# A change to a kernel

A Trainium2 kernel in Tile. Each change is traced through the code before it is run; then its result is given, and at the end why.

## The inputs

From the reference program:

~~~python
kernel_name = 'mk_seq_preln_d2_jaxref_r8_1dcbd8'
~~~

The reference program's inputs, by name, type and shape:

~~~text
L0_attn_x: float32 [8, 256, 128]
L0_attn_Wq: float32 [6, 128, 128]
L0_attn_Wk: float32 [6, 128, 128]
L0_attn_bq: float32 [6, 128]
L0_attn_bk: float32 [6, 128]
L0_attn_ln1_w: float32 [6, 128]
L0_attn_ln1_b: float32 [6, 128]
L0_attn_ln2_w: float32 [6, 128]
L0_attn_ln2_b: float32 [6, 128]
L0_attn_ln3_w: float32 [6, 128]
L0_attn_ln3_b: float32 [6, 128]
L0_attn_W1: float32 [6, 512, 128]
L0_attn_b1: float32 [6, 512]
L0_attn_W2: float32 [6, 128, 512]
L0_attn_b2: float32 [6, 128]
L0_ffn_router_DE: float32 [128, 8]
L0_ffn_w1_eDF: float32 [8, 128, 352]
L0_ffn_w3_eDF: float32 [8, 128, 352]
L0_ffn_w2_eFD: float32 [8, 352, 128]
L0_ffn_ws1_DF: float32 [128, 352]
L0_ffn_ws3_DF: float32 [128, 352]
L0_ffn_ws2_FD: float32 [352, 128]
L1_attn_ln_g: float32 [128]
L1_attn_ln_b: float32 [128]
L1_attn_in_proj_w: float32 [512, 128]
L1_attn_conv_w: float32 [256, 4]
L1_attn_conv_b: float32 [256]
L1_attn_x_proj_w: float32 [40, 256]
L1_attn_dt_proj_w: float32 [256, 8]
L1_attn_dt_proj_b: float32 [256]
L1_attn_A_log: float32 [256, 16]
L1_attn_D: float32 [256]
L1_attn_out_proj_w: float32 [128, 256]
L1_attn_res_scale: float32 []
L1_ffn_wqkv: float32 [2, 128, 1536]
L1_ffn_q_scale: float32 [2, 64]
L1_ffn_k_scale: float32 [2, 64]
L1_ffn_wo: float32 [2, 512, 128]
L1_ffn_ln_g: float32 [2, 128]
L1_ffn_ln_b: float32 [2, 128]
L1_ffn_w1: float32 [2, 128, 682]
L1_ffn_b1: float32 [2, 682]
L1_ffn_w2: float32 [2, 341, 128]
L1_ffn_b2: float32 [2, 128]
~~~

## The kernel

This version passes the check below. Parts that the changes do not touch are left out, as marked.

~~~python
from contextlib import ExitStack
import numpy as np
import concourse.bass as bass
import concourse.tile as tile
from concourse import mybir
from concourse._compat import with_exitstack
from concourse.masks import make_identity
F32 = mybir.dt.float32
BF16 = mybir.dt.bfloat16
I32 = mybir.dt.int32
AF = mybir.ActivationFunctionType
ALU = mybir.AluOpType
AX = mybir.AxisListType
PSUM = bass.MemoryType.PSUM
P = 128
NB = 8
T = 256
NC = T // P
# ... lines 19 to 26 left out
DEPTH1, HEADS1, DH1, WIN = 2, 8, 64, 64
INNER = HEADS1 * DH1
# ... lines 29 to 41 left out
def model_kernel(ctx: ExitStack, tc: tile.TileContext, A: dict, out: bass.AP):
    nc = tc.nc
    const = ctx.enter_context(tc.tile_pool(name="const", bufs=1))
    state = ctx.enter_context(tc.tile_pool(name="state", bufs=1))
    small = ctx.enter_context(tc.tile_pool(name="small", bufs=4))
# ... lines 47 to 83 left out
    wmoe = s_moe.enter_context(tc.tile_pool(name="wmoe", bufs=1, side="right"))
# ... lines 85 to 143 left out
    with ExitStack() as s0:
        wts = s0.enter_context(tc.tile_pool(name="wts", bufs=2))
        c0 = s0.enter_context(tc.tile_pool(name="c0", bufs=1))
        hp = s0.enter_context(tc.tile_pool(name="hp", bufs=2))
        wk = s0.enter_context(tc.tile_pool(name="wk", bufs=2))
        ep = s0.enter_context(tc.tile_pool(name="ep", bufs=4))
        mo = s0.enter_context(tc.tile_pool(name="mo", bufs=2))
        dgp = s0.enter_context(tc.tile_pool(name="dgp", bufs=4))
        ps_s = s0.enter_context(tc.tile_pool(name="ps_s", bufs=6, space=PSUM))
        ps_m = s0.enter_context(tc.tile_pool(name="ps_m", bufs=2, space=PSUM))
# ... lines 154 to 179 left out
        slots = {}
# ... lines 181 to 208 left out
        def plan(n, l, b):
# ... lines 210 to 213 left out
            def f_transpose():
                v["w"] = ws[l]
                v["h"] = hs[b]
                pt = ps_m.tile([P, NC, P], F32, name="pt", tag="m")
# ... lines 218 to 223 left out
            def f_qk():
                wa = v["w"][0]
                pqk = ps_m.tile([P, 2, T], F32, name="pqk", tag="m")
# ... lines 227 to 250 left out
            def s_matmul(k):
                ss = [ps_s.tile([P, 2, T], F32, name="s", tag="s") for g in range(4)]
# ... lines 253 to 286 left out
            def mix(c, part):
                if part == 0:
                    v["pacc", c] = ps_m.tile([P, T], F32, name="pacc", tag="m")
# ... lines 290 to 313 left out
            def r_transpose():
                pnw = ps_m.tile([P, NC, T], F32, name="pnw", tag="m")
# ... lines 316 to 325 left out
            def r_mix():
                psa = ps_m.tile([P, NC, P], F32, name="psa", tag="m")
# ... lines 328 to 354 left out
            def r_transpose2():
                pt = ps_m.tile([P, NC, P], F32, name="pt2", tag="m")
# ... lines 357 to 365 left out
            def r_ff1(half):
                if half == 0:
                    v["r"] = wk.tile([P, 4, T], F32, name="r", tag="r")
                pf = ps_m.tile([P, 2, T], F32, name="pf", tag="m")
# ... lines 370 to 381 left out
            def r_ff2():
                po = ps_m.tile([P, NC, P], F32, name="po", tag="m")
# ... lines 384 to 442 left out
        def sm(shape, name, bufs=2, dtype=F32):
            return mo.tile(shape, dtype, name=name, tag=name, bufs=bufs)
        def bank():
            return ps_s.tile([P, 2, T], F32, name="pe", tag="s").rearrange("p a t -> p (a t)")
        def small_bank():
            return ps_m.tile([P, 2, T], F32, name="pk", tag="m").rearrange("p a t -> p (a t)")
# ... lines 449 to 516 left out
                nc.vector.tensor_copy(v["at"], pl)
# ... lines 518 to 647 left out
                nc.tensor.matmul(v["py"], w2[:fn, NE, k, :], v["m", k][:fn], start=(k == 0), stop=(k == 2))
# ... lines 649 to 694 left out
    wlate = ctx.enter_context(tc.tile_pool(name="wlate", bufs=1))
# ... lines 696 to 708 left out
    qks = late("qks", [P, DEPTH1 * 2 * DH1], A["qks"].partition_broadcast(P))
    rot = late("rot", [P, 2, NC, 2, DH1], A["rot"])
# ... lines 711 to 713 left out
    with ExitStack() as s2:
        c2 = s2.enter_context(tc.tile_pool(name="c2", bufs=1))
        wk = s2.enter_context(tc.tile_pool(name="swk", bufs=2))
        ps_d = s2.enter_context(tc.tile_pool(name="ps_d", bufs=1, space=PSUM))
        ps_u = s2.enter_context(tc.tile_pool(name="ps_u", bufs=2, space=PSUM))
        ps_y = s2.enter_context(tc.tile_pool(name="ps_ym", bufs=1, space=PSUM))
        ps_m = s2.enter_context(tc.tile_pool(name="ps_mm", bufs=1, space=PSUM))
# ... lines 721 to 730 left out
        slots = {}
        def at(slot, order, fn):
            slots.setdefault(slot, []).append((order, len(slots[slot]) if slot in slots else 0, fn))
        def state_space(p, t0):
# ... lines 735 to 737 left out
            def bank():
                if p == 0:
                    return ps_u.tile([P, 2, T2], F32, name="pm", tag="u")[:, 0, :]
                return ps_m.tile([P, T2], F32, name="pm", tag="m")
# ... lines 742 to 888 left out
            def scan(n):
                da = das[(NU * p + n) % len(das)].rearrange("p h k t -> p (h k t)")
                pu = v["pu", n]
                nc.vector.tensor_tensor(pu, pu, v["bc", 0].unsqueeze(1).to_broadcast([P, 2, T2]), ALU.mult)
                h = wk.tile([P, 2, T2], F32, name="h", tag="h", bufs=3)
                nc.vector.tensor_tensor_scan(
                    h.rearrange("p h t -> p (h t)"), da, pu.rearrange("p h t -> p (h t)"), 0.0, ALU.mult, ALU.add
                )
                v["h", n] = h
            def weigh(n):
                hc = wk.tile([P, 2, T2], F32, name="hc", tag="hc", bufs=4)
                nc.gpsimd.tensor_tensor(hc, v["h", n], v["bc", 1].unsqueeze(1).to_broadcast([P, 2, T2]), ALU.mult)
                v["hc", n] = hc
            def skip(f):
                v["py", f] = ps_y.tile([P, T2], F32, name="py", tag="y")
                nc.tensor.matmul(v["py", f], dgd[:, f, :], v["xc"][:, f, :], start=True, stop=False)
            def sums(n):
                for k in range(4):
                    f, g, j = where(n + k // 2, k % 2)
                    nc.tensor.matmul(
                        v["py", f][32 * g : 32 * g + 32, :], ysel[:, j, :], v["hc", n + k // 2][:, k % 2, :],
                        start=False, stop=(j == 3),
                    )
            def gated(f):
                if f == 0:
                    v["y"] = wk.tile([P, 2, T2], F32, name="y", tag="y")
                nc.vector.tensor_tensor(v["y"][:, f, :], v["py", f], v["zs"][:, f, :], ALU.mult)
            def project():
                v["pp"] = bank()
                for c in range(4):
                    for f in range(2):
                        nc.tensor.matmul(
                            v["pp"][:, c * P : (c + 1) * P], v["y"][:, f, c * P : (c + 1) * P], outp[:, f, :],
                            start=(f == 0), stop=(f == 1),
                        )
            def residual():
                pp = v["pp"].rearrange("p (k n d) -> p k n d", k=2, n=NC)
                for k in range(2):
                    x = xs[2 * p + k]
                    nc.vector.scalar_tensor_tensor(x, pp[:, k], resc, x, ALU.mult, ALU.add)
            steps_ = [
                (-28, 6, collect), (-25, 5, pick), (-24, 5, stats), (-23, 5, scale), (-23, 6, again),
                (-22, 5, scale_again), (-22, 6, norm), (-21, 4, turn), (-20, 5, turned), (-20, 6, keep, 0), (-19, 6, keep, 1),
                (-9, 4, steps, 0), (-8, 5, parts, 0), (-8, 6, steps, 1), (-7, 5, parts, 1), (-7, 6, decay),
                (-7, 6, rows, 0), (-6, 4, rows_out, 0), (-6, 6, rows, 1), (-5, 4, rows_out, 1),
                (-6, 5, square, 0), (-6, 6, square, 1), (-6, 6, factor, 0), (-5, 5, square, 2), (-5, 6, factor, 1),
                (-5, 6, square, 3), (-4, 5, factor, 2), (-4, 6, factor, 3), (-4, 7, sum_), (-3, 4, times),
                (2, 2, skip, 0), (NU // 2 + 2, 6, skip, 1),
                (NU // 2 + 2, 4, gated, 0), (NU + 2, 4, gated, 1), (NU + 3, 3, project), (NU + 4, 4, residual),
            ]
            if p == 0:
                steps_ += [
                    (-19, 4, conv, 0), (-19, 5, silu, "pc", 0), (-18, 4, conv, 1), (-18, 5, silu, "pc", 1),
                    (-17, 4, gates, 0), (-17, 5, silu, "pz", 0), (-17, 6, gates, 1), (-17, 7, silu, "pz", 1), (-16, 4, exp_table),
                ]
            else:
                steps_ += [
                    (-19, 4, conv, 0), (-18, 5, raw, "pc", 0), (-17, 4, conv, 1), (-16, 5, raw, "pc", 1),
                    (-15, 4, gates, 0), (-14, 5, raw, "pz", 0), (-12, 6, gates, 1), (-11, 5, raw, "pz", 1),
                    (-10, 5, silu, "pc", 0), (-10, 5, silu, "pc", 1), (-10, 5, silu, "pz", 0), (-10, 5, silu, "pz", 1),
                    (-10, 5, exp_table),
                ]
            for n in range(NU):
                steps_ += [
                    (n - 2, 0, spread_dt, n, 0), (n - 1, 0, spread_u, n, 0),
                    (n - 2, 1, spread_dt, n, 1), (n - 1, 1, spread_u, n, 1),
                    (n - 2, 2, decays, n), (n, 2, scan, n), (n, 3, weigh, n),
                ]
                if n % 2 == 1:
                    steps_.append((n + 2, 3, sums, n - 1))
            for slot, order, fn, *args in steps_:
                at(t0 + slot, order, lambda fn=fn, args=args: fn(*args))
        for p in range(NB // 2):
            state_space(p, NU * p)
        for k, (t, src) in enumerate(late_loads):
            at(4 + k, 9, lambda t=t, src=src: nc.sync.dma_start(t, src))
        with tc.manual_schedule():
            for slot in sorted(slots):
                for _, _, fn in sorted(slots[slot], key=lambda x: x[:2]):
                    fn()
    with ExitStack() as s3:
        c3 = s3.enter_context(tc.tile_pool(name="c3", bufs=1))
        wk = s3.enter_context(tc.tile_pool(name="lwk", bufs=2))
        ps_s = s3.enter_context(tc.tile_pool(name="ps_sl", bufs=3, space=PSUM))
        ps_m = s3.enter_context(tc.tile_pool(name="ps_ml", bufs=5, space=PSUM))
        tabs = []
        lift = c3.tile([P, 1], F32, name="lift", tag="lift")
        nc.vector.memset(lift, 10.0 * LN2)
        H2 = DH1 // 2
        HF = P // 2
        qk4 = qks.rearrange("p (l a d) -> p l a d", l=DEPTH1, a=2)
        for l in range(DEPTH1):
            tb = c3.tile([P, 2, NC, 2, DH1], F32, name=f"tab{l}", tag=f"tab{l}")
            for c in range(NC):
                nc.vector.tensor_tensor(tb[:, 0, c], rot[:, 0, c], qk4[:, l], ALU.mult)
                nc.vector.tensor_tensor(tb[:, 1, c, :, 0:H2], rot[:, 1, c, :, 0:H2], qk4[:, l, :, H2:], ALU.mult)
                nc.vector.tensor_tensor(tb[:, 1, c, :, H2:], rot[:, 1, c, :, H2:], qk4[:, l, :, 0:H2], ALU.mult)
            tabs.append(tb)
        maskb = c3.tile([P, NC, 4, P], BF16, name="maskb", tag="maskb")
        nc.vector.tensor_copy(maskb, mask1.unsqueeze(2).to_broadcast([P, NC, 4, P]))
        identb = c3.tile([P, P], BF16, name="identb", tag="identb")
        nc.vector.tensor_copy(identb, ident)
        ys = []
        for b in range(NB):
            y = c3.tile([P, T + 1], F32, name=f"y{b}", tag=f"y{b}")
            nc.gpsimd.memset(y[HF:P, 0:1], 0.0)
            ys.append(y)
        SLOTS = 16
        slots = {}
        def at(slot, order, fn):
            slots.setdefault(slot, []).append((order, len(slots[slot]) if slot in slots else 0, fn))
        def mean_var(src, key):
            st = small.tile([P, NC, 6], F32, name="st", tag=f"lst{key}", bufs=2)
            mv = small.tile([P, NC, 2], F32, name="mv", tag=f"lmv{key}", bufs=2)
            for i in range(NC):
                nc.vector.bn_stats(st[:, i, :], src[:, i, :])
            for i in range(NC):
                nc.vector.bn_aggr(mv[:, i, :], st[:, i, :])
            return mv
        def inv_std(mv, key):
            rs = small.tile([P, NC], F32, name="rs", tag=f"lrs{key}", bufs=2)
            rsqrt(rs, mv[:, :, 1])
            return rs
        def normal(dst, src, mv, rs):
            for i in range(NC):
                nc.vector.tensor_scalar(
                    dst[:, i, :], src[:, i, :], mv[:, i, 0:1], rs[:, i : i + 1], ALU.subtract, ALU.mult
                )
        def transposed(src):
            pt = ps_m.tile([P, NC, P], F32, name="ptn", tag="m")
            for i in range(NC):
                nc.tensor.transpose(pt[:, i, :], src[:, i, :], ident)
            return pt
        def enter(b, t0):
            v = {}
            def stats():
                v["mv"] = mean_var(xs[b], 0)
            def scale():
                v["rs"] = inv_std(v["mv"], 0)
            def norm():
                v["y"] = wk.tile([P, NC, P], F32, name="yin", tag="yin")
                normal(v["y"], xs[b], v["mv"], v["rs"])
            def turn():
                v["pt"] = transposed(v["y"]).rearrange("p n t -> p (n t)")
            def store():
                nc.vector.tensor_copy(ys[b][0:HF, 0:T], v["pt"][0:HF, :])
                nc.vector.tensor_copy(ys[b][HF:P, 1 : T + 1], v["pt"][HF:P, :])
            for slot, order, fn in ((-6, 5, stats), (-5, 5, scale), (-4, 5, norm), (-3, 4, turn), (-2, 5, store)):
                at(t0 + slot, order, fn)
        def attention(l, b, t0):
            v = {}
            tb = tabs[l]
            yb = ys[b]
            def project(key, i, col):
                pq = ps_m.tile([P, INNER], F32, name="pq", tag="m")
                nc.tensor.matmul(
                    pq, yb[:, col : col + P], wqkv[:, l, i * INNER : (i + 1) * INNER], start=True, stop=True
                )
                v["p", key] = pq
            def value(key):
                vt = wk.tile([P, INNER], F32, name="v", tag=f"v{key}")
                if key == 1:
                    nc.gpsimd.tensor_copy(vt[0:HF, :], v["v", 0][HF:P, :])
                    nc.gpsimd.tensor_copy(vt[HF:P, :], v["v", 2][0:HF, :])
                else:
                    nc.scalar.copy(vt, v["p", key])
                v["v", key] = vt
            def square(c, i):
                sq = wk.tile([P, HEADS1, DH1], F32, name="sq", tag="sq")
                nc.scalar.activation(sq.rearrange("p h d -> p (h d)"), v["p", (c, i)], AF.Square)
                v["sq", c, i] = sq
            def rotate(c, i):
                pq = v["p", (c, i)].rearrange("p (h d) -> p h d", h=HEADS1)
                r1 = wk.tile([P, HEADS1, DH1], F32, name="r1", tag="r1", bufs=3)
                r2 = wk.tile([P, HEADS1, DH1], F32, name="r2", tag="r2", bufs=3)
                shf, shh = [P, HEADS1, DH1], [P, HEADS1, H2]
                nc.vector.tensor_tensor(r1, pq, tb[:, 0, c, i].unsqueeze(1).to_broadcast(shf), ALU.mult)
                nc.vector.tensor_tensor(
                    r2[:, :, 0:H2], pq[:, :, H2:], tb[:, 1, c, i, 0:H2].unsqueeze(1).to_broadcast(shh), ALU.mult
                )
                nc.vector.tensor_tensor(
                    r2[:, :, H2:], pq[:, :, 0:H2], tb[:, 1, c, i, H2:].unsqueeze(1).to_broadcast(shh), ALU.mult
                )
                v["r", c, i] = (r1, r2)
            def norms(c, i):
                if i == 1:
                    v["rn", c] = small.tile([P, 2, HEADS1], F32, name="rn", tag="rn", bufs=6)
                nc.vector.tensor_reduce(v["rn", c][:, i, :], v["sq", c, i], AX.X, ALU.add)
            def inverse(c):
                rn = v["rn", c]
                nc.vector.tensor_scalar(rn, rn, 1e-24, None, ALU.max)
                nc.scalar.activation(rn, rn, AF.Ln, scale=2.0**20)
                nc.scalar.activation(rn, rn, AF.Exp, scale=-0.5, bias=lift)
            def add(c, i):
                r1, r2 = v["r", c, i]
                nc.gpsimd.tensor_tensor(r1, r1, r2, ALU.add)
            def unit_keys(c):
                r1 = v["r", c, 1][0]
                nc.gpsimd.tensor_tensor(
                    r1, r1, v["rn", c][:, 1, :].unsqueeze(2).to_broadcast([P, HEADS1, DH1]), ALU.mult
                )
            def turn(c, i):
                flat = v["r", c, i][0].rearrange("p h d -> p (h d)")
                pt = ps_m.tile([P, 4, P], F32, name="ptq", tag="m")
                for k in range(4):
                    nc.tensor.transpose(pt[:, k, :], flat[:, k * P : (k + 1) * P], ident)
                v["pt", c, i] = pt
            def turned(c, i):
                if "qkt" not in v:
                    v["qkt"] = wk.tile([P, 2, 4, T], F32, name="qkt", tag="qkt")
                nc.scalar.copy(v["qkt"][:, i, :, c * P : (c + 1) * P], v["pt", c, i])
            def scores(c):
                ss = [ps_s.tile([P, 4, P], F32, name="sl", tag="s") for _ in range(2)]
                for s in ss:
                    nc.tensor.matmul(
                        s.rearrange("p j t -> p (j t)"), identb, maskb[:, c].rearrange("p j t -> p (j t)"),
                        start=True, stop=False,
                    )
                blocks = [(0, P, 0)] if c == 0 else [(0, HF, HF), (HF, HF, P)]
                for j in range(4):
                    for q0, nq, k0 in blocks:
                        for par in range(2):
                            rows = slice(HF * par, HF * par + HF)
                            nc.tensor.matmul(
                                ss[par][q0 : q0 + nq, j, :],
                                v["qkt"][rows, 0, j, c * P + q0 : c * P + q0 + nq],
                                v["qkt"][rows, 1, j, k0 : k0 + P],
                                start=False, stop=(j == 3),
                            )
                v["s", c] = ss
            def top(c):
                nm = small.tile([P, 2, 4], F32, name="nm", tag="nm", bufs=3)
                for par in range(2):
                    nc.vector.tensor_reduce(nm[:, par, :], v["s", c][par], AX.X, ALU.max, negate=True)
                rq = v["rn", c][:, 0, :].rearrange("p (j a) -> p a j", a=2)
                nc.vector.tensor_tensor(nm, nm, rq, ALU.mult)
                v["nm", c] = nm
            def expo(c, par):
                if par == 0:
                    v["e", c] = wk.tile([P, 2, 4, P], F32, name="el", tag="el")
                    v["rz", c] = small.tile([P, 2, 4], F32, name="rz", tag="rz", bufs=3)
                for j in range(4):
                    h = 2 * j + par
                    nc.scalar.activation(
                        v["e", c][:, par, j, :], v["s", c][par][:, j, :], AF.Exp,
                        scale=v["rn", c][:, 0, h : h + 1], bias=v["nm", c][:, par, j : j + 1],
                        accum_out=v["rz", c][:, par, j : j + 1],
                    )
            def divide(c, par):
                rz = v["rz", c][:, par, :]
                nc.vector.reciprocal(rz, rz)
                e = v["e", c][:, par]
                nc.gpsimd.tensor_tensor(e, e, rz.unsqueeze(2).to_broadcast([P, 4, P]), ALU.mult)
            def turn_e(c, par):
                pt = ps_m.tile([P, 4, P], F32, name="pte", tag="m")
                for j in range(4):
                    nc.tensor.transpose(pt[:, j, :], v["e", c][:, par, j, :], ident)
                v["pe", c, par] = pt
            def turned_e(c, par):
                if ("et", c) not in v:
                    v["et", c] = wk.tile([P, 2, 4, P], F32, name="et", tag="et")
                if par == 0:
                    nc.vector.tensor_copy(v["et", c][:, par], v["pe", c, par])
                else:
                    nc.scalar.copy(v["et", c][:, par], v["pe", c, par])
            def values(c):
                v["pav", c] = ps_m.tile([P, 4, P], F32, name="pav", tag="m")
                for j in range(4):
                    for q0, nq, key in [(0, P, 0)] if c == 0 else [(0, HF, 1), (HF, HF, 2)]:
                        for par in range(2):
                            hd = (2 * j + par) * DH1
                            nc.tensor.matmul(
                                v["pav", c][HF * par : HF * par + HF, j, q0 : q0 + nq],
                                v["v", key][:, hd : hd + DH1], v["et", c][:, par, j, q0 : q0 + nq],
                                start=True, stop=True,
                            )
            def valued(c):
                if c == 0:
                    v["ot"] = wk.tile([P, 4, T], F32, name="ot", tag="ot")
                    nc.scalar.copy(v["ot"][:, :, 0:P], v["pav", c])
                else:
                    nc.vector.tensor_copy(v["ot"][:, :, P:], v["pav", c])
            def out_proj():
                pn = ps_m.tile([P, T], F32, name="pn", tag="m")
                for k in range(4):
                    nc.tensor.matmul(pn, wo[:, l, k, :], v["ot"][:, k, :], start=(k == 0), stop=(k == 3))
                v["pn"] = pn
            def residual():
                for p0, off in ((0, 0), (HF, 1)):
                    y = yb[p0 : p0 + HF, off : off + T]
                    nc.vector.tensor_tensor(y, y, v["pn"][p0 : p0 + HF, :], ALU.add)
            for slot, order, fn, *args in (
                (0, 3, project, (0, 1), 1, 0), (1, 4, square, 0, 1), (1, 4, rotate, 0, 1), (2, 5, norms, 0, 1), (2, 6, add, 0, 1),
                (1, 3, project, (0, 0), 0, 0), (2, 4, square, 0, 0), (2, 4, rotate, 0, 0), (3, 5, norms, 0, 0), (3, 6, add, 0, 0),
                (4, 5, inverse, 0), (5, 6, unit_keys, 0),
                (2, 3, project, 0, 2, 0), (3, 4, value, 0),
                (3, 3, project, (1, 1), 1, P), (4, 4, square, 1, 1), (4, 4, rotate, 1, 1), (5, 5, norms, 1, 1), (5, 5, add, 1, 1),
                (4, 3, project, (1, 0), 0, P), (5, 4, square, 1, 0), (5, 4, rotate, 1, 0), (6, 5, norms, 1, 0), (6, 6, add, 1, 0),
                (7, 5, inverse, 1), (8, 6, unit_keys, 1),
                (6, 3, project, 2, 2, P), (7, 4, value, 2), (8, 6, value, 1),
                (5, 5, turn, 0, 0), (6, 5, turned, 0, 0), (7, 5, turn, 0, 1), (8, 3, turned, 0, 1),
                (8, 5, turn, 1, 0), (9, 4, turned, 1, 0), (10, 4, turn, 1, 1), (11, 4, turned, 1, 1),
                (9, 3, scores, 0), (10, 2, top, 0), (11, 3, expo, 0, 0), (12, 3, expo, 0, 1),
                (12, 3, scores, 1), (13, 2, top, 1), (14, 3, expo, 1, 0), (15, 3, expo, 1, 1),
                (12, 2, divide, 0, 0), (13, 3, divide, 0, 1), (13, 4, turn_e, 0, 0), (14, 4, turn_e, 0, 1),
                (14, 4, turned_e, 0, 0), (15, 2, turned_e, 0, 1), (16, 3, values, 0), (17, 3, valued, 0),
                (15, 2, divide, 1, 0), (16, 3, divide, 1, 1), (16, 4, turn_e, 1, 0), (17, 4, turn_e, 1, 1),
                (17, 3, turned_e, 1, 0), (18, 2, turned_e, 1, 1), (19, 3, values, 1), (20, 3, valued, 1),
                (21, 4, out_proj), (22, 4, residual),
            ):
                at(t0 + slot, order, lambda fn=fn, args=args: fn(*args))
        def feed_forward(l, b0, t0):
            v = {}
            def turn_in(k):
                y = ys[b0 + k][:, 0:T].rearrange("p (n t) -> p n t", n=NC)
                v["pt", k] = transposed(y)
            def stats(k):
                v["mv", k] = mean_var(v["pt", k], 1)
            def scale(k):
                v["rs", k] = inv_std(v["mv", k], 1)
            def norm(k):
                v["hk", k] = wk.tile([P, NC, P], F32, name="hk", tag="hk")
                normal(v["hk", k], v["pt", k], v["mv", k], v["rs", k])
            def turn_back(k):
                v["pb", k] = transposed(v["hk", k])
            def store(k):
                if k == 0:
                    v["hnt"] = wk.tile([P, 2 * T], F32, name="hnt", tag="hnt")
                nc.vector.tensor_scalar(
                    v["hnt"][:, k * T : (k + 1) * T], v["pb", k].rearrange("p n t -> p (n t)"),
                    colf[:, l, 6:7], colf[:, l, 7:8], ALU.mult, ALU.add,
                )
            def up(which, k):
                f0, fn = HCH[k]
                pg = ps_m.tile([P, 2 * T], F32, name=which, tag="m")
                w0 = f0 + (HID if which == "pg" else 0)
                nc.tensor.matmul(pg[:fn], wg1[:, l, w0 : w0 + fn], v["hnt"], start=True, stop=True)
                v[which, k] = pg
            def gelu():
                v["g"] = wk.tile([P, 3, 2 * T], F32, name="g", tag="g")
                for k, (f0, fn) in enumerate(HCH):
                    nc.scalar.activation(
                        v["g"][:fn, k, :], v["pg", k][:fn], AF.Gelu, bias=colf[:fn, l, 3 + k : 4 + k]
                    )
                nc.scalar.preload_act_table_set("natural_log_exp_and_others")
            def times(k):
                fn = HCH[k][1]
                nc.vector.scalar_tensor_tensor(
                    v["g"][:fn, k, :], v["pa", k][:fn], colf[:fn, l, k : k + 1], v["g"][:fn, k, :], ALU.add, ALU.mult
                )
            def down():
                pf = ps_m.tile([P, 2 * T], F32, name="pff", tag="m")
                for k, (f0, fn) in enumerate(HCH):
                    nc.tensor.matmul(pf, wg2[:fn, l, k, :], v["g"][:fn, k, :], start=(k == 0), stop=(k == 2))
                v["pf"] = pf
            def residual():
                for k in range(2):
                    y = ys[b0 + k]
                    if l == DEPTH1 - 1:
                        v["out", k] = wk.tile([P, NC, P], F32, name="yo", tag="yo")
                    for p0, off in ((0, 0), (HF, 1)):
                        ps = slice(p0, p0 + HF)
                        src = y[ps, off : off + T]
                        dst = src if l < DEPTH1 - 1 else v["out", k].rearrange("p n t -> p (n t)")[ps, :]
                        nc.vector.scalar_tensor_tensor(
                            dst, v["pf"][ps, k * T : (k + 1) * T], b2c[ps, l : l + 1], src, ALU.add, ALU.add
                        )
            def leave(k):
                pt = transposed(v["out", k])
                b = b0 + k
                nc.vector.tensor_tensor(xs[b], xs[b], pt, ALU.add)
                nc.sync.dma_start(out[b].rearrange("(c p) d -> p c d", p=P), xs[b])
            for slot, order, fn, *args in (
                (10, 3, turn_in, 0), (11, 5, stats, 0), (12, 5, scale, 0), (12, 6, norm, 0), (13, 5, turn_back, 0), (14, 5, store, 0),
                (26, 3, turn_in, 1), (27, 5, stats, 1), (28, 5, scale, 1), (28, 6, norm, 1), (29, 5, turn_back, 1), (30, 5, store, 1),
                (33, 4, up, "pg", 0), (36, 4, up, "pg", 1), (38, 4, up, "pg", 2), (39, 5, gelu),
                (40, 4, up, "pa", 0), (41, 5, times, 0), (42, 4, up, "pa", 1), (43, 5, times, 1),
                (43, 4, up, "pa", 2), (44, 5, times, 2), (46, 4, down), (48, 4, residual),
            ) + (((49, 4, leave, 0), (50, 4, leave, 1)) if l == DEPTH1 - 1 else ()):
                at(t0 + slot, order, lambda fn=fn, args=args: fn(*args))
        for n in range(DEPTH1 * NB):
            l, b = n // NB, n % NB
            if l == 0:
                enter(b, SLOTS * n)
            attention(l, b, SLOTS * n)
            if b % 2 == 1:
                feed_forward(l, b - 1, SLOTS * n)
        nc.scalar.preload_act_table_set("natural_log_exp_and_others")
        with tc.manual_schedule():
            for slot in sorted(slots):
                for _, _, fn in sorted(slots[slot], key=lambda x: x[:2]):
                    fn()
def _constants():
    pos = np.arange(T)
    rel = np.exp(-np.abs(pos[:, None] - pos[None, :]).astype(np.float64) / 16.0) * HEADS0
    rel16 = rel.reshape(NC, P, T).transpose(1, 0, 2)
    kmask = (np.arange(P)[:, None] // DH0 % 4 == np.arange(4)[None, :])
    sel32 = (np.arange(P)[:, None] % 32 == np.arange(32)[None, :])
    moec = np.concatenate(
        [np.arange(NE) - NE, np.arange(NE) * TT * P, np.arange(TT) * P, np.arange(MB) * P, np.arange(MB)]
    )
    tri = np.triu(np.ones((P, P)), 1)
    row, each = np.arange(P)[:, None, None], np.arange(4)[None, :, None]
    ssel = row % 32 == 8 * each + np.arange(P)[None, None, :] // NS
    ysel = 8 * each + row // NS == np.arange(32)[None, None, :]
    half = np.arange(0, DH1, 2, dtype=np.float32)
    inv = np.float32(1.0) / np.float32(10000.0) ** (half / np.float32(DH1))
    t = pos.astype(np.float32)
    fr = (t[:, None] * inv[None, :]).astype(np.float64)
    base = (half.astype(np.float64) + 0.4 * DH1) / (1.4 * DH1)
    sc = base[None, :] ** ((t.astype(np.float64) - T // 2) / (WIN // 2))[:, None]
    rot = np.empty((2, T, 2, 2, DH1 // 2))
# ... lines 1301 to 1304 left out
    rot = rot.reshape(2, NC, P, 2, DH1).transpose(2, 0, 1, 3, 4)
    i, j = np.arange(P)[:, None], np.arange(P)[None, :]
    tiles = ((i, j), (i % WIN + WIN, j))
# ... lines 1308 to 1361 left out
~~~

## The check

Each version is built for the chip and then run in the instruction-level simulator with its race detector on. The run must end, and the outputs must be finite and agree with the reference within bounds. A version can fail by a data race, a semaphore race, a deadlock, NaN or inf, wrong values, a read of memory that it has not written, or a refusal by the build. The simulator fills memory that was never written with NaN and refuses most reads of bytes that still belong to an earlier tile. Tile gives a tile its slot at its first write; tiles of one tag take their slots in the order in which the code first writes them, while other ready work may be reordered; a deadlock over slots is found when the kernel is built. The race detector takes semaphore waits and drains, with what follows from them, as order. Queue order serves between TensorE's matmuls and transposes, except in the row-tile case below; on another engine it does not order a compute instruction's write after an earlier compute instruction's read, whatever the distance. It also counts as data races, when nothing orders them, two engines on one PSUM bank and 32-partition quadrant, reads included; two matmuls from different row tiles of one tiling mode into one bank and quadrant; and two Pool instructions in which different Q7 cores both read or both write the same 16 partitions, the cores being counted from each operand's start partition. A wait on an engine's compute instruction covers its earlier compute instructions. Most reads of SBUF or PSUM bytes last written under another tensor's name are refused, padding included.

## Change 1, to the kernel above

~~~diff
--- before.py
+++ after.py
@@ -1054,13 +1054,13 @@
                     nc.scalar.copy(vt, v["p", key])
                 v["v", key] = vt
             def square(c, i):
-                sq = wk.tile([P, HEADS1, DH1], F32, name="sq", tag="sq")
+                sq = wk.tile([P, HEADS1, DH1], F32, name="sq", tag="sq", bufs=3)
                 nc.scalar.activation(sq.rearrange("p h d -> p (h d)"), v["p", (c, i)], AF.Square)
                 v["sq", c, i] = sq
             def rotate(c, i):
                 pq = v["p", (c, i)].rearrange("p (h d) -> p h d", h=HEADS1)
-                r1 = wk.tile([P, HEADS1, DH1], F32, name="r1", tag="r1", bufs=3)
-                r2 = wk.tile([P, HEADS1, DH1], F32, name="r2", tag="r2", bufs=3)
+                r1 = wk.tile([P, HEADS1, DH1], F32, name="r1", tag="r1", bufs=5)
+                r2 = wk.tile([P, HEADS1, DH1], F32, name="r2", tag="r2", bufs=5)
                 shf, shh = [P, HEADS1, DH1], [P, HEADS1, H2]
                 nc.vector.tensor_tensor(r1, pq, tb[:, 0, c, i].unsqueeze(1).to_broadcast(shf), ALU.mult)
                 nc.vector.tensor_tensor(
@@ -1095,7 +1095,7 @@
                 v["pt", c, i] = pt
             def turned(c, i):
                 if "qkt" not in v:
-                    v["qkt"] = wk.tile([P, 2, 4, T], F32, name="qkt", tag="qkt")
+                    v["qkt"] = wk.tile([P, 2, 4, T], F32, name="qkt", tag="qkt", bufs=3)
                 nc.scalar.copy(v["qkt"][:, i, :, c * P : (c + 1) * P], v["pt", c, i])
             def scores(c):
                 ss = [ps_s.tile([P, 4, P], F32, name="sl", tag="s") for _ in range(2)]
@@ -1125,7 +1125,7 @@
                 v["nm", c] = nm
             def expo(c, par):
                 if par == 0:
-                    v["e", c] = wk.tile([P, 2, 4, P], F32, name="el", tag="el")
+                    v["e", c] = wk.tile([P, 2, 4, P], F32, name="el", tag="el", bufs=3)
                     v["rz", c] = small.tile([P, 2, 4], F32, name="rz", tag="rz", bufs=3)
                 for j in range(4):
                     h = 2 * j + par
@@ -1146,7 +1146,7 @@
                 v["pe", c, par] = pt
             def turned_e(c, par):
                 if ("et", c) not in v:
-                    v["et", c] = wk.tile([P, 2, 4, P], F32, name="et", tag="et")
+                    v["et", c] = wk.tile([P, 2, 4, P], F32, name="et", tag="et", bufs=3)
                 if par == 0:
                     nc.vector.tensor_copy(v["et", c][:, par], v["pe", c, par])
                 else:
@@ -1207,7 +1207,7 @@
             def scale(k):
                 v["rs", k] = inv_std(v["mv", k], 1)
             def norm(k):
-                v["hk", k] = wk.tile([P, NC, P], F32, name="hk", tag="hk")
+                v["hk", k] = wk.tile([P, NC, P], F32, name="hk", tag="hk", bufs=3)
                 normal(v["hk", k], v["pt", k], v["mv", k], v["rs", k])
             def turn_back(k):
                 v["pb", k] = transposed(v["hk", k])
~~~

### Trace

1. The diff, in order. All hunks are `bufs` arguments in the last stage, pool `lwk` (default `bufs=2`), SBUF.
 - Tag `sq`: 2 to 3 slots, [128, 8, 64] F32, 2048 B a slot.
 - Tags `r1` and `r2`: 3 to 5 slots each, 2048 B a slot.
 - Tag `qkt`: 2 to 3, [128, 2, 4, 256] F32, 8192 B a slot.
 - Tag `el`: 2 to 3, [128, 2, 4, 128] F32, 4096 B a slot.
 - Tag `et`: 2 to 3, 4096 B a slot.
 - Tag `hk`: 2 to 3, [128, 2, 128] F32, 1024 B a slot.
 No PSUM pool, shape, index, engine or instruction changes.

2. `sq`. The write is `nc.scalar.activation(sq..., v["p", (c, i)], AF.Square)` and the read is `nc.vector.tensor_reduce(v["rn", c][:, i, :], v["sq", c, i], ...)`. For the first head the writes fall at slots 1, 2, 4, 5 and the reads at 2, 3, 5, 6. Trip 1 takes buffer 0, trip 2 buffer 1, trip 3 buffer 2, trip 4 buffer 0 again, whose reader ran at slot 2. The next head's first write, at slot 17, takes buffer 1, last read at slot 3. Each write fills all 512 columns, so no old byte is read under the new name.

3. `r1` and `r2`. Writes by `rotate` on the Vector engine fall at slots 1 (0,1), 2 (0,0), 4 (1,1), 5 (1,0). With three slots the fourth tile took the buffer of (0,1), whose last reader is `turn(0,1)` at slot 7, so the Vector queue stalled there until TensorE got to that transpose. With five slots (1,0) takes buffer 3 at once, and the next head's (0,1), at slot 17, takes buffer 4; its (0,0), at slot 18, takes buffer 1, last read at slot 5. Taking a strict rotation for the last head, number 16: its first tile is number 60, in buffer 0, whose previous tenant is number 55 of the head before, read by `turn(1,0)` of that head. Those reads lie before it.

4. Does removing that stall leave some pair unordered that it used to order? Vector work after `rotate(1,0)` may now run earlier, for instance `norms(1,0)` and `inverse(1)`. Each of their operands has a named producer: `norms` reads `sq`, written by ScalarE, and `inverse` works in place on `rn`. Tile tracks these reads and writes and emits the waits they need; an order that only the stall gave carries no operand in the printed lines. `r2` is written in two halves, `r2[:, :, 0:H2]` and `r2[:, :, H2:]`, together all 64 columns, before `add` reads it.

5. PSUM. `square` on ScalarE and `rotate` on VectorE both read the `pq` bank. The Trainium skill's PSUM page says that two engines on one bank and quadrant collide even when both read. Does `rotate`, no longer held by its output slot, now meet `square`? At slot 5 `square(1,0)` and `rotate(1,0)` share one tile, and the order there came from the bank tracker, which serializes two engines on one bank within a tensor, not from the `r1` slot. That dependency remains. Distinct tiles of tag `m` hold distinct banks: five slots there plus three for `s` make eight, as before.

6. Pool engine. `add` and `unit_keys` work in place on all 128 partitions of `r1`, `divide` on all 128 of `el`. `value(1)` is the only Pool code in the loop whose read and write operands start at different partitions, `vt[0:HF, :]` from `v["v", 0][HF:P, :]`, and it touches tags `v0`, `v1`, `v2`, which keep two slots. Can new placement put such a half access on bytes that a full Pool access uses? Buffers of different tags in `lwk` do not share addresses, so `v1` and `r1` stay apart. In `add` then `unit_keys` on one `r1`, core k serves the same 16 partitions both times, and Tile emits the wait for the write of `r1` between them. A Pool instruction first-writes only `v1` among the rotating tags of `lwk`, so no Pool slot wait is lost.

7. `qkt`. One tile a head: first write at slot 6 by `turned(0,0)`, last read by `scores(1)` at slot 12. `scores(0)` reads columns 0..127 of both i, written at slots 6 and 8. `scores(1)` reads key columns 64..255, the last of them written at slot 11. With three slots head 0 takes 0, head 1 takes 1, head 2 takes 2, head 3 takes 0. Every column read is written under the current name first, so a fresh third buffer full of NaN does no harm.

8. `el` and `et`. Two tiles a head. `expo(c, 0)` writes the par 0 half, `expo(c, 1)` the other; `divide` and `turn_e` read only the half already written (slot 12 order 2 for the first divide, after `expo(0,0)` at slot 11). `expo(0,1)` writes at slot 12 order 3 and `divide(0,1)` reads at 13. For `et`, `turned_e(0,0)` and `(0,1)` at 14 and 15 precede `values(0)` at 16; for c = 1, 17 and 18 precede 19. Each half is complete before its read.

9. `hk`. `norm(k)` writes both rows i = 0, 1, then `turn_back(k)` transposes one slot later. For one pair the writes are at 12 and 28; three slots only loosen this.

10. Deadlock. The issue order is fixed by `manual_schedule`, and as to slots a larger `bufs` only removes waits on older tiles. No first write moves, so no cycle can be added.

11. Space. Growth: 2048 + 4096 + 4096 + 8192 + 4096 + 4096 + 1024 = 27648 B, 27 KiB. Old `lwk`: `yin` 2048, `v0..v2` 12288, `sq` 4096, `r1` and `r2` 12288, `qkt` 16384, `el` and `et` 16384, `ot` 8192, `hk` 2048, `hnt` 4096, `g` 12288, `yo` 2048, in all 92160 B. New: 119808 B, 117 KiB. `c3` adds about 15 KiB: two tables 4096, `maskb` 2048, `identb` 256, eight `y` about 8448. That is about 132 KiB of the roughly 208 KiB that the Trainium skill's SBUF page leaves usable. The remainder, about 76 KiB, must hold `const`, `state`, `small` and `wlate`; the printed shapes put `wqkv`, `wo`, `qks` and `rot` near 19 KiB, and eight `xs` tiles would add about 8 KiB. The other allocations are left out, so the total cannot be formed; nothing printed brings it near the limit.

12. Weighing. No fault is certain on any schedule. The riskiest new access is `rotate(1,0)` running without the stall on buffer 0, and it is closed by a fresh buffer plus the tracked dependency on the shared `pq` bank. The only remaining doubt is the unprinted share of SBUF. The forecast is that the version passes, with a build refusal for space the likeliest alternative.

Verdict before the run: it passes the check (chance of passing: 87 in 100).

### Result

The version passed the check.

## Why change 1 passed

A near version deadlocked:

~~~text
DeadlockException: Deadlock detected!
Tile r1_17105 (needed by I-17107, InstTensorTensor from kernel.py::1065) is waiting for a slot of tag 'r1' (without tag= or offset=, a tile's tag is its name) of pool 'lwk' (bufs=3); all of that tag's slots are held by r1_17042, r1_17052, r1_17090.
Tile ptq_17113 (needed by I-17114, InstMatmult from kernel.py::1094) is waiting for a slot of tag 'm' of pool 'ps_ml' (bufs=4); all of that tag's slots are held by pg_17033, pg_17086, pn_17098, pq_17084.
If the tiles on a line above must be live at the same time, raise bufs= for their tag or give some of them another tag.
  line 1358, in kernel: with tile.TileContext(nc) as tc:
~~~

From that version to this one (the hunks that bear on the fault; 4 others are left out):

~~~diff
--- before.py
+++ after.py
@@ -970,6 +970,6 @@
         c3 = s3.enter_context(tc.tile_pool(name="c3", bufs=1))
         wk = s3.enter_context(tc.tile_pool(name="lwk", bufs=2))
-        ps_s = s3.enter_context(tc.tile_pool(name="ps_sl", bufs=4, space=PSUM))
-        ps_m = s3.enter_context(tc.tile_pool(name="ps_ml", bufs=4, space=PSUM))
+        ps_s = s3.enter_context(tc.tile_pool(name="ps_sl", bufs=3, space=PSUM))
+        ps_m = s3.enter_context(tc.tile_pool(name="ps_ml", bufs=5, space=PSUM))
         tabs = []
         lift = c3.tile([P, 1], F32, name="lift", tag="lift")
@@ -1055,11 +1055,11 @@
                 v["v", key] = vt
             def square(c, i):
-                sq = wk.tile([P, HEADS1, DH1], F32, name="sq", tag="sq")
+                sq = wk.tile([P, HEADS1, DH1], F32, name="sq", tag="sq", bufs=3)
                 nc.scalar.activation(sq.rearrange("p h d -> p (h d)"), v["p", (c, i)], AF.Square)
                 v["sq", c, i] = sq
             def rotate(c, i):
                 pq = v["p", (c, i)].rearrange("p (h d) -> p h d", h=HEADS1)
-                r1 = wk.tile([P, HEADS1, DH1], F32, name="r1", tag="r1", bufs=3)
-                r2 = wk.tile([P, HEADS1, DH1], F32, name="r2", tag="r2", bufs=3)
+                r1 = wk.tile([P, HEADS1, DH1], F32, name="r1", tag="r1", bufs=5)
+                r2 = wk.tile([P, HEADS1, DH1], F32, name="r2", tag="r2", bufs=5)
                 shf, shh = [P, HEADS1, DH1], [P, HEADS1, H2]
                 nc.vector.tensor_tensor(r1, pq, tb[:, 0, c, i].unsqueeze(1).to_broadcast(shf), ALU.mult)
~~~

The place that could most easily break is `rotate(1,0)`. It is the fourth `r1` tile of a head, and its write also frees the `pq` bank it reads. In the near version `r1` has three slots and `ps_ml` four. The message fits slots 4 and 5 of a head, likely as follows: `pq_17084` is the projection for `rotate(1,0)`, `r1_17105` its output, `pn_17098` the `out_proj` of the head before, and `ptq_17113` comes from `turn(0,0)`.

All three `r1` slots are freed only by that head's transposes, the first of which needs an `m` slot. The four `m` slots hold two `pg` tiles until `gelu`, `pn` until a Vector `residual` issued after `rotate(1,0)`, and `pq_17084` until `rotate(1,0)` itself. That closes the cycle.

Here `bufs=5` on `r1` and `r2` gives the fourth tile a slot at once, since at most four are live. `bufs=5` on `ps_ml`, already in the passing kernel, leaves a fifth `m` slot for the transpose; with it, three `r1` slots had sufficed. The `r1` and `r2` edit alone from the near version: not run. The rule, that a tile waits while all its tag's slots are held, comes from the message.

On a chip. No chip run of this version is shown, and a pass in the simulator leaves that open.

The trace in hindsight. The forecast was right. Step 10 decided it: larger `bufs` only removes slot waits. It never counted tag `m`, where the near version's cycle closes.

Step 3 is false at least twice. "the Vector queue stalled there until TensorE got to that transpose": the message lists any held slot of the tag, and (0,0) is freed first, by `turn(0,0)` at slot 5, not at slot 7. "number 55 of the head before": the last head's first tile is number 60 and the head before has 56 to 59, so 55 belongs to the head two before.

Step 10's "issue order is fixed by `manual_schedule`" was a guess. Step 11 rested on left-out allocations; the result settles that space suffices.

To carry over. When slot counts of a rotating SBUF tag change, count live tiles at the busiest slot both there and in the PSUM tag whose tiles its writers free and its readers need.
